# A change to a kernel

A Trainium2 kernel in raw Bass for eight cores. Each change is traced through the code before it is run; then its result is given, and at the end why.

## The inputs

From the reference program:

~~~python
kernel_name = 'mk_hybrid_d1_jaxref_r4_8f8ef9'
~~~

The reference program's inputs, by name, type and shape, before any split over the cores:

~~~text
L0_attn_a_x: float32 [8, 1024, 256]
L0_attn_a_wq: float32 [256, 256]
L0_attn_a_wk: float32 [256, 256]
L0_attn_a_wv: float32 [256, 256]
L0_attn_a_wo: float32 [256, 256]
L0_attn_a_wg1: float32 [256, 128]
L0_attn_a_wg2: float32 [128, 256]
L0_attn_a_norm_w: float32 [256]
L0_attn_b_Wq: float32 [256, 256]
L0_attn_b_bq: float32 [256]
L0_attn_b_Wk: float32 [256, 256]
L0_attn_b_bk: float32 [256]
L0_attn_b_Wv: float32 [256, 256]
L0_attn_b_bv: float32 [256]
L0_attn_b_Wo: float32 [256, 256]
L0_attn_b_bo: float32 [256]
L0_ffn_w_gate: float32 [704, 256]
L0_ffn_w_up: float32 [704, 256]
L0_ffn_w_down: float32 [256, 704]
~~~

## The kernel

This version passes the check below. Parts that the changes do not touch are left out, as marked.

~~~python
import numpy as np
from contextlib import ExitStack
import concourse.bass as bass
from concourse import mybir
F32 = mybir.dt.float32
BF16 = mybir.dt.bfloat16
I32 = mybir.dt.int32
ALU = mybir.AluOpType
ACT = mybir.ActivationFunctionType
AX = mybir.AxisListType
P = 128
D = 256
KD = D // P
INNER = 704
# ... lines 15 to 21 left out
class Sems:
    def __init__(self, nc, ctx, prefix):
        self.nc, self.ctx, self.prefix, self.made = nc, ctx, prefix, {}
    def __getitem__(self, name):
        if name not in self.made:
            self.made[name] = self.ctx.enter_context(self.nc.semaphore(f"{self.prefix}_{name}"))
# ... lines 28 to 36 left out
        self.name, self.made, self.n, self.data = name, made, n, data
# ... lines 38 to 44 left out
        self.nc, self.done, self.q = nc, done, q
# ... lines 46 to 113 left out
FFN_SEMS = ("stats", "moments", "rstd", "xn", "x_amax", "x_scale", "x_recip", "x_inv", "x_normed", "x_power", "x_magic", "x_rounded", "xq", "var_eps", "x_shifted", "x", "silu", "up", "h", "h_amax", "h_scale", "h_recip", "h_inv", "h_normed", "x_turned", "h_power", "h_magic", "h_rounded", "hq", "down", "h_turned", "h_shifted", "xqT", "gate", "hqT")
class Front:
    READY = 2
    def __init__(self, nc, ctx, tag, mem, buffers):
        self.nc, self.x, self.minus_half = nc, mem["x"], mem["minus_half"]
        self.done, self.b = Sems(nc, ctx, tag), buffers
        self.x_rows = Quantiser(nc, self.done, Quantised(
            name="x", made="xn", n=D // FP4_BLOCK, data=buffers["xn"], scale=buffers["scale"], inv=buffers["inv"],
            magic=buffers["magic"], out=buffers["xq"]))
    def statistics(self, dve, j):
        p, done = j % 2, self.done
# ... lines 125 to 130 left out
        p, done, rstd = j % 2, self.done, self.b["rstd"]
# ... lines 132 to 137 left out
    def normalise(self, dve, j):
        p, done = j % 2, self.done
        dve.wait_ge(done["rstd"], j + 1)
        if j >= 2:
            dve.wait_ge(done["xq"], j - 1)
        self.nc.vector.tensor_scalar(self.b["xn"][:, p, :], self.x[:, j, :], self.b["mv"][:, p, 0:1],
                                     self.b["rstd"][:, p, :], ALU.subtract, ALU.mult).then_inc(done["xn"], 1)
def front_buffers(sb):
    return {"stats": sb("stats", [P, 2, 6]), "mv": sb("mv", [P, 2, 2]), "rstd": sb("rstd", [P, 2, 1]),
            "xn": sb("xn", [P, 2, D]), "scale": sb("scale", [P, 2, D // FP4_BLOCK]),
            "inv": sb("inv", [P, 2, D // FP4_BLOCK]), "magic": sb("magic", [P, 2, D]), "xq": sb("xq", [P, 2, D])}
# ... lines 149 to 155 stand in the diff
    HALF = INNER // 2
    x = mem["x"]
    with ExitStack() as ctx:
        done = front.done
        def sb(name, shape, dt=F32):
            return ctx.enter_context(nc.sbuf_tensor(f"{tag}_{name}", shape, dt))
        def ps(name, shape, dt=F32):
            return ctx.enter_context(nc.psum_tensor(f"{tag}_{name}", shape, dt))
        def there(j):
            return 0 <= j < tiles
# ... lines 166 to 172 stand in the diff
        hinv = sb("hinv", [P, 2, HB])
        hmagic = sb("hmagic", [P, 2, INNER])
        hq = sb("hq", [P, 2, INNER])
# ... lines 176 to 183 stand in the diff
            return ap.rearrange("p (a n) -> p a n", a=2)
        X = front.x_rows
        H = Quantiser(nc, done, Quantised(name="h", made="h", n=HB, data=h, scale=hscale, inv=hinv, magic=hmagic,
                                          out=hq))
        LEFT, RIGHT = slice(0, 4 * P), slice(4 * P, INNER)
        def in_parts(j):
            return not attention and j == tiles - 1
        def ahead(j):
            return front.READY <= j < tiles
        if attention:
            proj = Projection(sb, ps, done, attention)
            proj.free_banks = [ap[:, a, :] for ap in (gate_ps, up_ps) for a in range(2)]
            last_slot, tail_end = TAIL_SLOT, tiles + ROWS_LAG
        else:
            proj, last_slot, tail_end = None, tiles + 2, tiles + 2
        if proj:
            unit_banks = [hT_ps[:, 0:4, :].rearrange("p n t -> p (n t)"), hT_ps[:, 4:8, :].rearrange("p n t -> p (n t)"),
                          shared_ps[:, :, :].rearrange("p a n -> p (a n)"), proj.misc[:, :], up_ps[:, 0, :],
                          up_ps[:, 1, :]]
        @block.sync
        def _(sp):
            if proj:
                sp.wait_ge(done["x_turned"], 1)
                sp.wait_ge(done["xqT"], 1)
                sp.wait_ge(done["stats"], front.READY + 1)
                sp.wait_ge(done["var_eps"], front.READY + 1)
                old.clear(sp)
                sp.sem_inc(attention["cleared"], 1)
            for n, (to, source) in enumerate(stores):
                sp.wait_ge(done["x"], tiles * (n + 1) // len(stores))
                sp.dma_start(to, source).then_inc(stored, 16)
            if stores:
                sp.wait_ge(stored, 16 * len(stores))
        @block.vector
        def _(dve):
            V = nc.vector
            def gated(j, p):
                dve.wait_ge(done["silu"], j + 1)
                dve.wait_ge(done["up"], j + 1)
# ... lines 223 to 268 left out
            def slot(t, p):
                if proj and t == 2:
                    dve.wait_ge(attention["cleared"], 1)
# ... lines 272 to 303 left out
            def first_maxima(units):
                for u in units:
                    ph, i, hh, half = UNITS[u]
                    dve.wait_ge(attention["done"]["unit"], u + 1)
                    V.tensor_reduce(attention["maxes"][:, ph, hh, i % HALF_TILES, half:half + 1],
                                    unit_banks[u % len(unit_banks)][:, 0:unit_keys(i, half)[0]], AX.X,
                                    ALU.max).then_inc(attention["done"]["unit_max"], 1)
# ... lines 311 to 336 left out
        def _(pool):
# ... lines 338 to 368 left out
            def slot(t, p):
                if proj and t == 2:
                    pool.wait_ge(attention["cleared"], 1)
# ... lines 372 to 395 left out
        def _(act):
            A = nc.scalar.activation
            def project_turned(c):
# ... lines 399 to 401 left out
                A(proj.xnT[:, :, :], proj.bank_turned(c, "x")[:, 0:KD, :], ACT.Copy).then_inc(done["p_xnT"], 1)
            def project_qk_out(c):
# ... lines 404 to 406 left out
                A(proj.qk[:, c % 2, :], proj.bank(c, "qk"), ACT.Copy).then_inc(done["p_qk_out"], 1)
            def project_v_out(c):
                act.wait_ge(done["p_v_mm"], c + 1)
                A(attention["V"][:, c, 0:HEADS_B * VW].rearrange("p (h n) -> p h n", n=VW)[:, :, 0:DH],
                  proj.by_head(proj.bank(c, "v")[:, 0:D]), ACT.Copy).then_inc(done["p_v_out"], 1)
# ... lines 412 to 414 left out
            def project_first_part(c):
# ... lines 416 to 418 left out
                for a in range(2):
                    last = A(proj.copies(c, a, 0), copied(proj.whole(c, a), a, 0), ACT.Copy)
                last.then_inc(done["p_part0"], 1)
            def project_second_part(c):
                act.wait_ge(done["p_rest"], c + 1)
                for a in range(2):
                    last = A(proj.copies(c, a, 1), copied(proj.left(a), a, 1), ACT.Copy)
                last.then_inc(done["p_part1"], 1)
            def project_rows_out(t, n):
# ... lines 428 to 431 left out
                A(proj.rows_of(c, n), proj.rows_bank(c, n), ACT.Copy).then_inc(done["p_rows_s"], 1)
            def slot(t, p):
                if proj and t == 2:
                    act.wait_ge(attention["cleared"], 1)
                if there(t + 1):
                    act.wait_ge(done["gate"], t + 2)
                    if t + 1 >= 2:
                        act.wait_ge(done["h"], t)
                    A(halves(silu[:, 1 - p, :]), gate_ps[:, :, 0:HALF], ACT.Silu).then_inc(done["silu"], 1)
                project_rows_out(t, 0)
                turned_first = proj and t == tiles
                if proj and there(t - PARTS_LAG) and not turned_first:
                    project_first_part(t - PARTS_LAG)
                if in_parts(t - 1):
                    act.wait_ge(done["h_turned_left"], 1)
                    act.wait_ge(done["down"], t - 2)
                    A(hqT[:, 1 - p, 0:4, :], hT_ps[:, 0:4, :], ACT.Copy).then_inc(done["hqT_left"], 1)
                    act.wait_ge(done["h_turned"], t)
                    A(hqT[:, 1 - p, 4, :], hT_ps[:, 4, :], ACT.Copy)
                    A(hqT[0:tail, 1 - p, 5, :], hT_ps[0:tail, 5, :], ACT.Copy).then_inc(done["hqT"], 1)
                elif there(t - 1):
                    act.wait_ge(done["h_turned"], t)
                    if t - 1 >= 2:
                        act.wait_ge(done["down"], t - 2)
# ... lines 456 to 462 stand in the diff
                    A(xqT[:, p, :, :], xT_ps, ACT.Copy).then_inc(done["xqT"], 1)
                if turned_first:
                    project_turned(t - MATMUL_LAG)
                    project_first_part(t - PARTS_LAG)
                project_rows_out(t, 1)
# ... lines 468 to 488 left out
            enter(act)
            in_slots(slot, front.READY - 4, last_slot)
            in_slots(tail_slot, last_slot, tail_end)
        @block.tensor
        def _(pe):
            def project(out, wT, p, a):
                for k in range(KD):
                    last = nc.tensor.matmul(out[:, a, 0:HALF], xqT[:, p, k, :],
# ... lines 497 to 499 left out
            def project_turn_rows(t, n):
# ... lines 501 to 507 left out
                else:
                    pe.wait_ge(done["silu"], tiles)
                a, first = n // 2, n % 2 * HEADS_ROWS
                for e in range(HEADS_ROWS):
                    last = nc.tensor.transpose(proj.rows_bank(c, n)[:, e, :], proj.parts[
                        :, c % 2, a, first + e, :, :].rearrange("p s d -> p (s d)"), mem["ident_b"][:, :])
                last.then_inc(done["p_rows_turned"], 1)
            def project_qk(c):
# ... lines 516 to 518 left out
                for k in range(KD):
                    nc.tensor.matmul(proj.bank(c, "qk"), proj.xnT[:, k, :], proj.w["qkv"][:, k, 0:2 * D],
                                     start=k == 0, stop=False)
                nc.tensor.matmul(proj.bank(c, "qk"), mem["ones_rows"][:, :], proj.w["bias"][:, 0:2 * D],
                                 start=False, stop=True).then_inc(done["p_qk_mm"], 1)
            def project_v(c):
                pe.wait_ge(done["p_v_out"] if proj.alone(c) else done["p_qk_out"], c + (not proj.alone(c)))
                for k in range(KD):
                    nc.tensor.matmul(proj.bank(c, "v")[:, 0:D], proj.xnT[:, k, :],
                                     proj.w["qkv"][:, k, 2 * D:3 * D], start=k == 0, stop=False)
                nc.tensor.matmul(proj.bank(c, "v")[:, 0:D], mem["ones_rows"][:, :], proj.w["bias"][:, 2 * D:3 * D],
                                 start=False, stop=True).then_inc(done["p_v_mm"], 1)
            def project_turn_x(c):
# ... lines 532 to 536 left out
                if proj.alone(c):
                    pe.wait_ge(done["silu"], tiles)
                    pe.wait_ge(done["h"], tiles)
                for k in range(KD):
                    last = nc.tensor.transpose(proj.bank_turned(c, "x")[:, k, :], proj.xn[:, c % 2, k * P:(k + 1) * P],
                                               ident[:, :])
                last.then_inc(done["p_x_turned"], 1)
# ... lines 544 to 550 stand in the diff
                    for a in range(2):
                        last = project(gate_ps, wgT, 1 - p, a)
                    last.then_inc(done["gate"], 1)
                    if t + 1 >= 1:
                        pe.wait_ge(done["h"], t + 1)
                    project(up_ps, wuT, 1 - p, 0)
                project_turn_rows(t, 0)
                if there(t - 1):
# ... lines 559 to 563 left out
                        pe.wait_ge(done["hqT"], t - 1)
                    for k in range(HK):
                        if in_parts(t - 1) and k == 4:
                            last.then_inc(done["h_turned_left"], 1)
                            pe.wait_ge(done["hq"], t)
                        rows = tail if k == HK - 1 else P
# ... lines 570 to 576 stand in the diff
                    if there(t - 2):
                        pe.wait_ge(done["x"], t - 1)
                    for k in range(KD):
                        last = nc.tensor.transpose(xT_ps[:, k, :], xq[:, p, k * P:(k + 1) * P],
                                                   ident[:, :])
                    last.then_inc(done["x_turned"], 1)
# ... lines 583 to 585 left out
                if there(t + 1):
                    project(up_ps, wuT, 1 - p, 1).then_inc(done["up"], 1)
# ... lines 588 to 590 left out
                if there(t - 1):
# ... lines 592 to 595 left out
                    pe.wait_ge(done["xqT"], min(t + 3, tiles))
# ... lines 597 to 608 left out
            def first_unit(u):
                ph, i, hh, half = UNITS[u]
                keys, masked = unit_keys(i, half)
                if u == 0:
                    pe.wait_ge(attention["filled"], 2 * 16)
                    pe.wait_ge(done["p_rows_v"], proj.emptied(HALF_TILES - 1, 2))
                    pe.wait_ge(done["p_rows_s"], ROW_GROUPS * 2)
                if u < len(unit_banks):
                    name = ("hqT", "hqT", "x", "p_xnT", "p_qk_out", "p_v_out")[u]
                    pe.wait_ge(done[name], tiles)
                else:
                    pe.wait_ge(attention["done"]["unit_max"], u - len(unit_banks) + 1)
                bank, h = unit_banks[u % len(unit_banks)], PHASES[ph][1] * GROUP + hh
                nc.tensor.matmul(bank[:, 0:keys], attention["QT"][:, 0, h, i * P:(i + 1) * P],
                                 attention["KT"][:, h, 0:keys], start=True, stop=False)
                nc.tensor.matmul(bank[:, keys - P:keys], mem["ident_b"][:, :], proj.w["mask_q"][:, :], start=False,
                                 stop=True).then_inc(attention["done"]["unit"], 1)
# ... lines 626 to 640 left out
BATCH, CHUNKS = 1, 8
CORES = 8
HEADS_A = 2
# ... lines 644 to 685 left out
def gla_phase(nc, block, done, mem, tag, tiles, w, loads, lent, held, attention, front):
    x = mem["x"]
    H2 = HEADS_A * P
    with ExitStack() as ctx:
        def sb(name, shape, dt=F32):
            return ctx.enter_context(nc.sbuf_tensor(f"{tag}_{name}", shape, dt))
        def ps(name, shape, dt=F32):
            return ctx.enter_context(nc.psum_tensor(f"{tag}_{name}", shape, dt))
        def there(j):
            return 0 <= j < tiles
        def hands_on(j):
            return j < tiles - 1
        ident, ident_b, minus_half = mem["ident"], mem["ident_b"], mem["minus_half"]
# ... lines 699 to 712 left out
        gate = sb("gate", [P, DEEP, D])
# ... lines 714 to 722 left out
        att = sb("att", [P, DEEP, HEADS_A, P])
# ... lines 724 to 775 left out
        def direct_blocks(i):
            L = LEVELS[i]
            at = (LEVELS[i] - LEVELS[DIRECT[0]]) * HEADS_A
            bank = score_ps[:, 1, at:at + HEADS_A * L].rearrange("p (h n) -> p h n", h=HEADS_A)
# ... lines 780 to 789 left out
        def _(sp):
# ... lines 791 to 798 left out
            for n, (name, order) in enumerate((("KT", "p h t -> p (h t)"), ("QT", "p a h t -> p (a h t)"))):
                if name == "QT":
                    sp.wait_ge(done["w_turned"], len(groups))
                sp.dma_start(attention[name][ROWS:P].rearrange(order).bitcast(F32),
                             loads["fills"][n]).then_inc(attention["filled"], 16)
        @block.vector
        def _(dve):
# ... lines 806 to 852 left out
            def query_level(j, p, i):
# ... lines 854 to 858 left out
                L = LEVELS[i - 1]
# ... lines 860 to 864 left out
            def take_diagonal(j, p):
# ... lines 866 to 870 left out
                V.tensor_tensor(att[:, p, :, :], diag_ps, eye2[:, :, :], ALU.mult).then_inc(done["att_diag"], 1)
            def take_level(j, p, i):
                L = LEVELS[i]
# ... lines 874 to 876 left out
                dve.wait_ge(done["att_diag" if i == 0 else "att%d" % (i - 1)], j + 1)
                V.copy_predicated(halves(att[:, p, :, :].rearrange("p h n -> p (h n)"), L)[:, :, 1, :],
                                  mask[:, i, :, :].rearrange("p h (b l) -> p (h b) l", l=L),
                                  level_ps(i).rearrange("p h (b l) -> p (h b) l", l=L)
                                  ).then_inc(done["att%d" % i], 1)
            def gate_output(j, p):
                dve.wait_ge(done["o_sum"], j + 1)
                dve.wait_ge(done["gate"], j + 1)
# ... lines 885 to 892 left out
            def split_bias():
                rows, to = loads["bias"], attention["w"]["bias"]
                dve.wait_ge(*loads["att"])
# ... lines 896 to 934 left out
            def weights_powers(n):
# ... lines 936 to 938 left out
                c, _, size = piece(n)
# ... lines 940 to 947 left out
            def weights(t, stage):
# ... lines 949 to 1028 left out
            dve.wait_ge(loads["ident"], 16)
            for hd in range(HEADS_A):
                V.tensor_copy(eye2[:, hd, :], ident[:, :]).then_inc(done["eye"], 1)
# ... lines 1032 to 1037 left out
        def _(pool):
            G = nc.gpsimd
            def constants():
# ... lines 1041 to 1045 left out
                G.memset(mem["ones_rows"][:], 1.0).then_inc(done["made"], 1)
# ... lines 1047 to 1049 left out
                pool.wait_ge(loads["ident"], 16)
                G.tensor_copy(ident_b[:], ident[:]).then_inc(done["made"], 1)
# ... lines 1052 to 1062 left out
            def key_level(j, p, i):
                L = LEVELS[i - 1]
# ... lines 1065 to 1093 left out
            def fill_values():
                G.memset(attention["V"][:], 0.0).then_inc(done["v_filled"], 1)
# ... lines 1096 to 1146 left out
        def _(act):
            A = nc.scalar.activation
            def keys_out(j, p):
# ... lines 1150 to 1153 left out
                A(ksT[:, p, :], ksT_ps, ACT.Copy).then_inc(done["kT"], 1)
            def normalise(j, p):
                act.wait_ge(done["rstd"], j + 1)
                if j >= DEEP:
                    act.wait_ge(done["x_turned"], j - DEEP + 1)
# ... lines 1159 to 1164 left out
            def weights_roundings(n):
# ... lines 1166 to 1171 left out
                A(magic, magic, ACT.Copy, bias=ROUND, scale=ROUND).then_inc(done["w_magic"], 1)
            def normed_out(j, p):
                act.wait_ge(done["x_turned"], j + 1)
                if j >= DEEP:
                    act.wait_ge(done["vg"], j - DEEP + 1)
                A(xnT[:, p, :, :], xT_ps, ACT.Copy).then_inc(done["xnT"], 1)
            def gates(j, p):
# ... lines 1179 to 1191 left out
                A(f[:, p, :], kk[:, p, :], ACT.Copy, bias=1.0, scale=-1.0).then_inc(done["f"], 1)
# ... lines 1193 to 1201 left out
                A(flip[:, p, :], flip[:, p, :], ACT.Copy, bias=1.0, scale=-2.0).then_inc(done["flip"], 1)
            def values_out(j, p):
# ... lines 1204 to 1207 left out
                A(g1[:, p, :], g1_ps, ACT.Copy).then_inc(done["g1"], 1)
                A(v[:, p, :], v_ps, ACT.Copy).then_inc(done["v"], 1)
                act.wait_ge(done["v"], j + 1)
                A(vb[:, p, :], v[:, p, :], ACT.Copy).then_inc(done["vb"], 1)
            def output_gate(j, p):
# ... lines 1213 to 1215 left out
                A(gate[:, p, :], g2_ps, ACT.Sigmoid).then_inc(done["gate"], 1)
# ... lines 1217 to 1232 left out
            def output_added(j):
                act.wait_ge(done["out"], j + 1)
                A(x[:, j, :], out_ps, ACT.Copy).then_inc(done["x"], 1)
# ... lines 1236 to 1243 left out
            def next_state(j):
# ... lines 1245 to 1247 left out
                A(state_s[:, 0, :, :], u_ps[:, 1, :, :], ACT.Copy).then_inc(done["state"], 1)
            def take_direct(j, p, i):
                L = LEVELS[i]
# ... lines 1251 to 1253 left out
                last.then_inc(done["att%d" % i], 1)
# ... lines 1255 to 1305 left out
        def _(pe):
            mm = nc.tensor.matmul
            def turn_x(j, p):
                pe.wait_ge(done["xn"], j + 1)
                if j == 0:
                    pe.wait_ge(loads["ident"], 16)
# ... lines 1312 to 1315 left out
                last.then_inc(done["x_turned"], 1)
            def diagonal(j, p):
# ... lines 1318 to 1320 left out
                pe.wait_ge(done["gate"], j + 1)
# ... lines 1322 to 1326 left out
            def scores(j, p, i):
                L = LEVELS[i]
                if i == LATE:
                    if j >= 1:
                        pe.wait_ge(done["att%d" % (NL - 1)], j)
                elif i == 0:
                    if j >= 1:
                        pe.wait_ge(done["att%d" % (LATE - 1)], j)
                else:
                    pe.wait_ge(done["att%d" % (i - 1)], j + 1)
# ... lines 1337 to 1364 left out
            def outputs(j, p):
                pe.wait_ge(done["qs%d" % NL], j + 1)
                pe.wait_ge(done["att%d" % (NL - 1)], j + 1)
# ... lines 1368 to 1413 left out
            def project_gate(j, p):
                pe.wait_ge(done["v"], j + 1)
                mm(g2_ps, g1[:, p, :], w["g2"][:, :], start=True, stop=True).then_inc(done["g2"], 1)
            def turn_output(j, p):
                pe.wait_ge(done["on"], j + 1)
                for k in range(KD):
                    last = nc.tensor.transpose(oT_ps[:, k, :], o[:, p, k * P:(k + 1) * P], ident[:, :])
                last.then_inc(done["o_turned"], 1)
            def project_output(j, p):
                pe.wait_ge(done["oT"], j + 1)
                pe.wait_ge(done["xnT"], min(j + 5, tiles))
                for k in range(KD):
                    mm(out_ps, oT[:, p, k, :], w["o"][:, k, :], start=k == 0, stop=False)
                mm(out_ps, ident[:, :], x[:, j, :], start=False, stop=True).then_inc(done["out"], 1)
            def turn_weights(n):
                if n == 0:
                    pe.wait_ge(done["w_quantised"], WEIGHT_PIECES)
                    pe.wait_ge(done["q0"], tiles)
                if n == 1:
                    pe.wait_ge(done["gate"], tiles)
# ... lines 1434 to 1486 left out
HEADS_B, DH = 16, 16
TILES_B = 8
SEQ = TILES_B * P
HALF_TILES = TILES_B // 2
# ... lines 1491 to 1497 left out
GROUP = 4
GROUPS = HEADS_B // GROUP
QHALF = 512
# ... lines 1501 to 1511 left out
SCORE_RING, UNIT_RING = 3, 3
PHASES = [(qh, g) for qh in range(2) for g in range(GROUPS)]
# ... lines 1514 to 1519 left out
UNITS = [(ph,) + u for ph in range(len(PHASES)) for u in phase_units(ph)]
# ... lines 1521 to 1575 left out
class Projection:
    def __init__(self, sb, ps, done, attention):
        self.w, self.done = attention["w"], done
# ... lines 1579 to 1589 left out
        self.misc = ps("p_misc", [P, 512])
# ... lines 1591 to 1594 left out
    def bank(self, c, use):
        if self.alone(c) and use != "x":
            return self.free_banks[2] if use == "qk" else self.free_banks[3][:, 0:D]
        return self.misc[:, :] if use == "qk" else self.misc[:, 0:D]
    def bank_turned(self, c, use):
        return self.bank(c, use).rearrange("p (n t) -> p n t", t=P)
# ... lines 1601 to 1625 left out
    def rows_bank(self, c, n):
        return self.free_banks[n % 2][0:ROWS, :].bitcast(BF16).rearrange("p (h t) -> p h t", t=P)
    def rows_of(self, c, n):
        a, first = n // 2, n % 2 * HEADS_ROWS
        heads = slice(first, first + HEADS_ROWS)
        if a == 0:
# ... lines 1632 to 1638 stand in the diff
        def sb(name, shape, dt=F32):
            return ctx.enter_context(nc.sbuf_tensor(f"{tag}_{name}", shape, dt))
        def ps(name, shape, dt=F32):
            return ctx.enter_context(nc.psum_tensor(f"{tag}_{name}", shape, dt))
        ident, ident_b = mem["ident"], mem["ident_b"]
        NMAX = GROUP * HALF_TILES
        maxes = attention["maxes"]
        minus_max = sb("minus_max", [P, NMAX])
        max_parts = sb("max_parts", [P, 2, NMAX], BF16)
        max_rows = sb("max_rows", [2 * NMAX, P], BF16)
        PT = sb("PT", [P, 2, GROUP, QHALF])
        OT = sb("OT", [P, QHALF])
        recip = sb("recip", [P, 4, GROUP])
        att = sb("att", [P, TILES_B, D])
        attT = sb("attT", [P, 2, KD, P])
        ST = ps("ST", [P, SCORE_RING, 512])
        MX = ps("MX", [P, UNIT_RING, 512])
        OT_ps = ps("OT_ps", [P, 512])
        misc = ps("misc", [P, 512])
# ... lines 1658 to 1666 stand in the diff
        @block.sync
        def _(sp):
            enter(sp)
            for ph, (qh, g) in enumerate(PHASES):
                sp.wait_ge(done["max_rows"], ph + 1)
                sp.dma_start(QT[ROWS:ROWS + 2, qh, g * GROUP:(g + 1) * GROUP, :].rearrange(
                    "s h (i q) -> s (h i) q", q=P), max_rows[:, :]).then_inc(done["max_in"], 16)
        @block.vector
        def _(dve):
            VE = nc.vector
            def max_units(units):
                for u in units:
                    ph, i, hh, half = UNITS[u]
                    dve.wait_ge(done["unit"], u + 1)
                    VE.tensor_reduce(maxes[:, ph, hh, i % HALF_TILES, half:half + 1],
                                     MX[:, u % UNIT_RING, 0:unit_keys(i, half)[0]], AX.X,
                                     ALU.max).then_inc(done["unit_max"], 1)
            def max_end(ph):
                dve.wait_ge(done["unit_max"], UNITS_END[ph])
# ... lines 1686 to 1696 left out
            def divide_half(ph):
                qh, g = PHASES[ph]
                dve.wait_ge(done["OT_turned"], ph + 1)
                turned = misc[:, :].rearrange("p (i h n) -> p i h n", i=4, h=GROUP)
                VE.reciprocal(recip[:, :, :], turned[:, :, :, DH]).then_inc(done["recip"], 1)
                dve.wait_ge(done["recip"], ph + 1)
                VE.tensor_tensor(
# ... lines 1704 to 1706 left out
                    ALU.mult).then_inc(done["att"], 1)
            def add_output(c):
                if c == 0:
                    dve.wait_ge(done["biased"], TILES_B)
# ... lines 1711 to 1740 left out
        def _(pool):
# ... lines 1742 to 1747 left out
            for j in range(front.READY):
                front.x_rows.round_all(pool, j)
        @block.scalar
        def _(act):
            A = nc.scalar.activation
            def take_half(ph):
# ... lines 1754 to 1756 left out
                A(OT[:, :], OT_ps[:, :], ACT.Copy).then_inc(done["OT"], 1)
            def rows_out(ph):
# ... lines 1759 to 1761 left out
                A(max_rows[:, :], misc_max, ACT.Copy).then_inc(done["max_rows"], 1)
            def turned_out(c):
# ... lines 1764 to 1766 left out
                A(attT[:, c % 2, :, :], turn_bank(c)[:, 0:D].rearrange("p (k t) -> p k t", t=P),
                  ACT.Copy).then_inc(done["attT"], 1)
            enter(act)
            rows_out(0)
            for m, (ph, s) in enumerate(STEPS):
                cs = first_query(m)
                for hh in range(GROUP):
# ... lines 1774 to 1777 left out
                        act.wait_ge(done["weighted"], m - 1)
                    A(PT[:, m % 2, hh, cs:QHALF], ST[:, (GROUP * m + hh) % SCORE_RING, cs:QHALF],
                      ACT.Exp, scale=SCALE_B).then_inc(done["exp"], 1)
                if m in MAX_STEPS[1:]:
                    rows_out(MAX_STEPS.index(m, 1))
# ... lines 1783 to 1788 stand in the diff
        def _(pe):
            mm = nc.tensor.matmul
            def max_unit(u):
                ph, i, hh, half = UNITS[u]
                keys, masked = unit_keys(i, half)
                at, k_first = i % HALF_TILES * P, half * QHALF
                if u >= UNIT_RING:
                    pe.wait_ge(done["unit_max"], u - UNIT_RING + 1)
                h = PHASES[ph][1] * GROUP + hh
                last = mm(MX[:, u % UNIT_RING, 0:keys], QT[:, PHASES[ph][0], h, at:at + P],
                          KT[:, h, k_first:k_first + keys], start=True, stop=not masked)
                if masked:
                    last = mm(MX[:, u % UNIT_RING, keys - P:keys], ident_b[:, :], w["mask_q"][:, :],
# ... lines 1802 to 1812 left out
            def scores(m, hh):
# ... lines 1814 to 1819 left out
                if n >= SCORE_RING:
                    pe.wait_ge(done["exp"], n - SCORE_RING + 1)
# ... lines 1822 to 1829 left out
            def weigh(m):
# ... lines 1831 to 1836 left out
                for hh in range(GROUP):
                    at = (g * GROUP + hh) * VW
                    last = mm(OT_ps[hh * 32:(hh + 1) * 32, cs:QHALF], V[:, kt, at:at + VCOLS],
                              PT[:, m % 2, hh, cs:QHALF], start=kt == 0, stop=kt == HALF_TILES * (qh + 1) - 1)
                last.then_inc(done["weighted"], 1)
            def turn_half(ph):
                pe.wait_ge(done["OT"], ph + 1)
                wait_misc("finish", ph)
                for i in range(4):
                    last = nc.tensor.transpose(misc_turned[:, i, :], OT[:, i * P:(i + 1) * P], ident[:, :])
                last.then_inc(done["OT_turned"], 1)
            def turn_output(c):
                pe.wait_ge(done["att"], GROUPS * (c // HALF_TILES + 1))
                if c < HALF_TILES:
                    wait_misc("turn", c)
                elif c < HALF_TILES + 2:
                    pe.wait_ge(done["unit_max"], len(UNITS))
                else:
                    pe.wait_ge(done["attT"], c - 1)
                for k in range(KD):
                    last = nc.tensor.transpose(turn_bank(c)[:, k * P:(k + 1) * P], att[:, c, k * P:(k + 1) * P],
                                               ident[:, :])
                last.then_inc(done["att_turned"], 1)
            def project_output(c):
                if c < HALF_TILES:
                    wait_misc("out", c)
                else:
                    pe.wait_ge(done["exp"], GROUP * len(STEPS))
                    pe.wait_ge(done["attT"], c + 1)
                    if c >= HALF_TILES + 2:
                        pe.wait_ge(done["x_sum"], c - 1)
                for k in range(KD):
# ... lines 1869 to 1874 stand in the diff
                max_unit(u)
            for hh in range(GROUP):
                scores(0, hh)
            for m, (ph, s) in enumerate(STEPS):
                units = list(step_units(m))
                def next_unit():
                    if units:
                        max_unit(units.pop(0))
                for hh in range(SCORE_RING):
# ... lines 1884 to 1888 left out
                if m in OUT_STEPS:
                    turn_output(OUT_STEPS.index(m))
                if m - 1 in OUT_STEPS:
                    project_output(OUT_STEPS.index(m - 1))
                weigh(m)
                if s == 0 and ph > 0:
                    turn_half(ph - 1)
                for hh in range(SCORE_RING, GROUP):
                    next_unit()
                    if m + 1 < len(STEPS):
# ... lines 1899 to 1910 stand in the diff
    with ExitStack() as ctx:
        def sb(name, shape, dt=F32):
            return ctx.enter_context(nc.sbuf_tensor(name, shape, dt))
        def sem(name):
            return ctx.enter_context(nc.semaphore(name))
        x = sb("x_all", [P, BATCH * CHUNKS, D])
        mem = {"x": x, "ident": sb("ident", [P, P]), "ident_b": sb("ident_b", [P, P], BF16),
               "minus_half": sb("minus_half", [P, 1]), "ones_rows": sb("ones_rows", [3, P], BF16)}
        ffn_shapes = (("wgT", (P, KD, INNER)), ("wuT", (P, KD, INNER)), ("wdT", (P, HK, D)))
        ffn_w = [sb(n, list(s)) for n, s in ffn_shapes]
        x_loaded, ident_loaded = {j: sem("x_loaded%d" % j) for j in (0, 2)}, sem("ident_loaded")
        rows_loaded = {n: sem("rows_loaded_" + n) for n in ("gate", "up", "down")}
        gla_loaded = {use: sem("gla_loaded_" + use) for use in ("qk", "vg", "out")}
        att_loaded, masks_loaded, stored = sem("att_loaded"), sem("masks_loaded"), sem("stored")
# ... lines 1925 to 1930 left out
        att_w = {"qkv": wt("qkv", [P, KD, 3 * D]), "bias": wt("bias", [3, 3 * D], BF16),
                 "cos": wt("cos", [P, TILES_B, DH]), "sin": wt("sin", [P, TILES_B, DH]),
                 "wo": wt("wo", [P, KD, D]), "bo": wt("bo", [P, D]),
                 "mask_q": wt("mask_q", [P, P], BF16), "mask_k": wt("mask_k", [P, P], BF16)}
        attention = {"w": att_w, "QT": sb("att_QT", [P, 2, HEADS_B, QHALF], BF16),
                     "KT": sb("att_KT", [P, HEADS_B, SEQ], BF16),
                     "V": sb("att_V", [P, TILES_B, (HEADS_B - 1) * VW + VCOLS]),
                     "filled": sem("att_filled"), "cleared": sem("gla_cleared")}
        fronts = front_buffers(lambda name, shape: sb("front_" + name, shape))
        front1 = Front(nc, ctx, "ffn1", mem, fronts)
        front1.done.reserve(FFN_SEMS)
        block = ctx.enter_context(nc.Block())
        gla_sems = ctx.enter_context(ExitStack())
        gla_done = Sems(nc, gla_sems, "gla")
        def gla_over(engine):
            engine.wait_ge(gla_done["w_turned"], len(weight_groups(ffn_w)))
            engine.wait_ge(gla_done["x"], BATCH * CHUNKS)
            engine.wait_ge(front1.done["xq"], front1.READY)
            engine.wait_ge(front1.done["x_rounded"], front1.READY)
            engine.wait_ge(att_loaded, 16 * len(att_loads))
        with ExitStack() as first_half:
            def early(name, shape):
                return first_half.enter_context(nc.sbuf_tensor(name, list(shape), F32))
# ... lines 1954 to 1972 left out
            first = [(mem["ident"][:], consts["ident"], ident_loaded), (x[:, 0:2, :], by_tile[:, 0:2, :], x_loaded[0])]
            first += [(dst, src, gla_loaded[use]) for dst, src, use in gla_loads[0:5]]
            weight_rows = []
            for t, (n, m) in enumerate((("gate", f["gate"]), ("up", f["up"]))):
                weight_rows += [(rows[:, t * HK * D:(t * HK + HK - 1) * D].rearrange("p (r k) -> p r k", k=D),
                                 m[0:full, :].rearrange("(r p) k -> p r k", p=P), rows_loaded[n]),
                                (rows[0:tail, (t * HK + HK - 1) * D:(t + 1) * HK * D], m[full:INNER, :], rows_loaded[n])]
            weight_rows += [(rows[:, 2 * HK * D:].rearrange("p (r k) -> p r k", k=INNER), by_rows(f["down"]),
                             rows_loaded["down"])]
            weight_rows.insert(4, (x[:, 2:BATCH * CHUNKS, :], by_tile[:, 2:BATCH * CHUNKS, :], x_loaded[2]))
# ... lines 1983 to 1985 left out
            rows_of_piece = {0: (rows_loaded["gate"], 32), HK * D // WEIGHT_PIECE: (rows_loaded["up"], 32),
                             2 * HK * D // WEIGHT_PIECE: (rows_loaded["down"], 16)}
            loads = {"bias": bias, "att": (att_loaded, 16 * len(att_loads)), "masks": masks_loaded, "score_masks": masks,
                     "later_counts": [(att_loaded, 16 * len(att_loads))], "x": x_loaded, "rows": rows_of_piece,
                     "gla": gla_loaded, "ident": ident_loaded,
# ... lines 1991 to 1995 left out
            gla_phase(nc, block, gla_done, mem, "gla", BATCH * CHUNKS, w, loads, lent, ffn_w, attention, front1)
        gla_sems.close()
        att_done = Sems(nc, ctx, "att")
        attention["done"] = att_done
        attention["maxes"] = sb("att_maxes", [P, len(PHASES), GROUP, HALF_TILES, 2])
        ffn_phase(nc, block, mem, "ffn1", CHUNKS, ffn_w, front1, gla_over, attention, gla_done)
        front2 = Front(nc, ctx, "ffn2", mem, fronts)
        def ffn1_over(engine):
            d = front1.done
            engine.wait_ge(d["p_rows_turned"], ROW_GROUPS * TILES_B)
            engine.wait_ge(d["p_rows_v"], ROWS_BY_VECTOR)
            engine.wait_ge(d["p_rows_s"], ROW_GROUPS * TILES_B - ROWS_BY_VECTOR)
            engine.wait_ge(d["p_sinq"], TILES_B)
            engine.wait_ge(attention["filled"], 2 * 16)
        def attention_over(engine):
            engine.wait_ge(att_done["out"], TILES_B)
# ... lines 2012 to 2020 stand in the diff
    inv_freq = (1.0 / 10000.0 ** (np.arange(0, DH, 2, dtype=np.float32) / DH)).astype(np.float32)
    angle = (np.arange(SEQ, dtype=np.float32)[:, None] * inv_freq).astype(np.float32).astype(np.float64)
    cos, sin = np.cos(angle), np.sin(angle)
    by_tile = lambda t: np.ascontiguousarray(
        t.reshape(TILES_B, P, DH).transpose(1, 0, 2).astype(np.float32))
    row, col = np.arange(P)[:, None], np.arange(P // 2)
    levels = np.stack([(row >= 2 * L * (col // L)) & (row < 2 * L * (col // L) + L) for L in LEVELS], axis=1)
    return {
        "ident": eye,
# ... lines 2030 to 2063 left out
~~~

## The check

Each version is built for the chip and then run in the instruction-level simulator with its race detector on. The run must end, and the outputs must be finite and agree with the reference within bounds. A version can fail by a data race, a semaphore race, a deadlock, NaN or inf, wrong values, a read of memory that it has not written, or a refusal by the build. The simulator fills memory that was never written with NaN and refuses most reads of bytes that still belong to an earlier tile.

## Change 1, to the kernel above

~~~diff
--- before.py
+++ after.py
@@ -149,7 +149,8 @@
 def in_slots(slot, first, end, unroll=2):
     for t in range(first, end):
         slot(t, t % unroll)
-def ffn_phase(nc, block, mem, tag, tiles, weights, front, enter, attention=None, old=None, stores=(), stored=None):
+def ffn_phase(nc, block, mem, tag, tiles, weights, front, enter, attention=None, old=None, stores=(), stored=None,
+              begun=None):
     HB = INNER // FP4_BLOCK
     HK = -(-INNER // P)
     tail = INNER - (HK - 1) * P
@@ -166,7 +167,7 @@
         ident, minus_half = mem["ident"], mem["minus_half"]
         wgT, wuT, wdT = weights
         xq = front.b["xq"]
-        xqT = sb("xqT", [P, 2, KD, P])
+        xqT = begun["xqT"] if begun else sb("xqT", [P, 2, KD, P])
         silu = sb("silu", [P, 2, INNER])
         h = sb("h", [P, 2, INNER])
         hscale = sb("hscale", [P, 2, HB])
@@ -176,8 +177,12 @@
         hqT = sb("hqT", [P, 2, HK, P])
         gate_ps = ps("gate_ps", [P, 2, 512])
         up_ps = ps("up_ps", [P, 2, 512])
-        hT_ps = ps("hT_ps", [P, 8, P])
-        shared_ps = ps("shared_ps", [P, 2, D])
+        if begun:
+            shared_ps, _ = ps("shared_ps", [P, 2, D]), ps("unused", [P, 512])
+            hT_ps = ps("hT_ps", [P, 8, P])
+        else:
+            hT_ps = ps("hT_ps", [P, 8, P])
+            shared_ps = ps("shared_ps", [P, 2, D])
         xT_ps = shared_ps[:, 0, :].rearrange("p (k n) -> p k n", k=KD)
         down_ps = shared_ps[:, 1, :]
         def halves(ap):
@@ -456,7 +461,7 @@
                     A(hqT[:, 1 - p, 0:HK - 1, :], hT_ps[:, 0:HK - 1, :], ACT.Copy)
                     A(hqT[0:tail, 1 - p, HK - 1, :], hT_ps[0:tail, HK - 1, :],
                       ACT.Copy).then_inc(done["hqT"], 1)
-                if there(t + 2):
+                if there(t + 2) and not (begun and t == -2):
                     act.wait_ge(done["x_turned"], t + 3)
                     if t + 2 >= 2:
                         act.wait_ge(done["up"], t + 1)
@@ -544,7 +549,7 @@
             def slot(t, p):
                 if proj and t == 2:
                     pe.wait_ge(attention["cleared"], 1)
-                if there(t + 1):
+                if there(t + 1) and not (begun and t == -1):
                     pe.wait_ge(done["xqT"], t + 2)
                     if t + 1 >= 1:
                         pe.wait_ge(done["silu"], t + 1)
@@ -570,7 +575,7 @@
                         last = nc.tensor.transpose(hT_ps[0:rows, k, :],
                                                    hq[:, 1 - p, k * P:k * P + rows], ident[:, :])
                     last.then_inc(done["h_turned"], 1)
-                if there(t + 2):
+                if there(t + 2) and not (begun and t == -2):
                     pe.wait_ge(done["xq"], t + 3)
                     if t + 2 >= 1:
                         pe.wait_ge(done["xqT"], t + 2)
@@ -1632,7 +1637,7 @@
             at = c % HALF_TILES * P
             return self.rows[0][0:ROWS, c // HALF_TILES, heads, at:at + P]
         return self.rows[1][0:ROWS, heads, c * P:(c + 1) * P]
-def attention_phase(nc, block, done, mem, tag, attention, front, enter):
+def attention_phase(nc, block, done, mem, tag, attention, front, enter, begun):
     x = mem["x"]
     w, QT, KT, V = (attention[n] for n in ("w", "QT", "KT", "V"))
     with ExitStack() as ctx:
@@ -1658,9 +1663,12 @@
         misc_turned = misc[:, :].rearrange("p (n t) -> p n t", t=P)
         misc_max = misc[0:2 * NMAX, 0:P // 2].bitcast(BF16)
         def turn_bank(c):
-            return misc[:, :] if c < HALF_TILES else MX[:, c % 2, :]
+            return misc[:, :] if c < HALF_TILES or c % 2 else MX[:, 2, :]
         def out_bank(c):
-            return misc[:, 0:D] if c < HALF_TILES else ST[:, c % 2, 0:D]
+            if c < HALF_TILES:
+                return misc[:, 0:D]
+            return MX[:, 0, 0:D] if c % 2 else OT_ps[:, 0:D]
+        next_xT = MX[:, 1, 0:D].rearrange("p (k n) -> p k n", k=KD)
         def first_query(m):
             ph, kt = STEPS[m]
             return max(0, kt * P - PHASES[ph][0] * QHALF)
@@ -1783,6 +1791,8 @@
                 if m in OUT_STEPS:
                     turned_out(OUT_STEPS.index(m))
             take_half(len(PHASES) - 1)
+            act.wait_ge(front.done["x_turned"], 1)
+            A(begun["xqT"][:, 0, :, :], next_xT, ACT.Copy).then_inc(front.done["xqT"], 1)
             for c in range(HALF_TILES, TILES_B):
                 turned_out(c)
         @block.tensor
@@ -1869,6 +1879,18 @@
                     last = mm(out_bank(c), attT[:, c % 2, k, :], w["wo"][:, k, :], start=k == 0,
                               stop=k == KD - 1)
                 last.then_inc(done["out"], 1)
+            def next_turn_x():
+                pe.wait_ge(front.done["xq"], 1)
+                pe.wait_ge(done["unit_max"], len(UNITS))
+                for k in range(KD):
+                    last = nc.tensor.transpose(next_xT[:, k, :], front.b["xq"][:, 0, k * P:(k + 1) * P], ident[:, :])
+                last.then_inc(front.done["x_turned"], 1)
+            def next_project(weight, bank, a):
+                half = INNER // 2
+                for k in range(KD):
+                    last = mm(ST[:, bank, 0:half], begun["xqT"][:, 0, k, :],
+                              begun[weight][:, k, a * half:(a + 1) * half], start=k == 0, stop=k == KD - 1)
+                return last
             enter(pe)
             turn_maxima(0)
             for u in range(UNITS_END[0], EARLY_UNITS):
@@ -1899,12 +1921,18 @@
                         scores(m + 1, hh)
                 while units:
                     next_unit()
+            next_turn_x()
             turn_half(len(PHASES) - 1)
+            pe.wait_ge(front.done["xqT"], 1)
+            next_project("gate", 0, 0)
             turn_output(HALF_TILES)
+            turn_output(HALF_TILES + 1)
+            next_project("gate", 1, 1).then_inc(front.done["gate"], 1)
             for c in range(HALF_TILES, TILES_B):
-                if c + 1 < TILES_B:
-                    turn_output(c + 1)
                 project_output(c)
+                if c + 2 < TILES_B:
+                    turn_output(c + 2)
+            next_project("up", 2, 0)
 def hybrid_block(nc, x_in, out, a, b, f, consts):
     HK = -(-INNER // P)
     tail = INNER - (HK - 1) * P
@@ -2012,9 +2040,10 @@
             engine.wait_ge(att_done["attT"], TILES_B)
             engine.wait_ge(att_done["x_sum"], TILES_B)
             engine.wait_ge(att_done["biased"], TILES_B)
-        attention_phase(nc, block, att_done, mem, "att", attention, front2, ffn1_over)
+        begun = {"xqT": sb("ffn2_xqT", [P, 2, KD, P]), "gate": ffn_w[0], "up": ffn_w[1]}
+        attention_phase(nc, block, att_done, mem, "att", attention, front2, ffn1_over, begun)
         ffn_phase(nc, block, mem, "ffn2", CHUNKS, ffn_w, front2, attention_over, None, None,
-                  [(out[c * P:(c + 1) * P, :], x[:, c, :]) for c in range(CHUNKS)], stored)
+                  [(out[c * P:(c + 1) * P, :], x[:, c, :]) for c in range(CHUNKS)], stored, begun)
 def shape_constants():
     eye = np.eye(P, dtype=np.float32)
     after = np.triu(np.ones((P, P), np.float32), 1) * MASKED
~~~

### Trace

1. Hunks in order.
 - `ffn_phase` gains `begun=None`.
 - `xqT` comes from `begun` when given.
 - With `begun`, PSUM is allocated as gate, up, shared, `unused`, hT.
 - ACT skips the xT copy at t=-2.
 - PE skips gate and up half 0 at t=-1, and the x transpose at t=-2.
 - `attention_phase` gains `begun`.
 - `turn_bank` and `out_bank` move for c>=4, and `next_xT` is `MX[:, 1, 0:D]`.
 - ACT copies `next_xT` to xqT slot 0 after the last `take_half`.
 - PE gains `next_turn_x` and `next_project`, and a reordered tail.
 - The caller allocates `ffn2_xqT` and passes `begun` to both phases.

2. PSUM map, taking allocation in order from a freed space. Attention: ST banks 0-2, MX 3-5, OT_ps 6, misc 7. ffn2: gate_ps is [P,2,512] fp32, banks 0-1; up_ps 2-3; shared_ps is 2*256*4 = 2048 bytes, bank 4; unused 5; hT_ps is 8*128*4 = 4096 bytes, banks 6-7. The total is eight. `ST[:, 0]` and `ST[:, 1]` coincide with the two gate halves, `ST[:, 2]` with `up_ps[:, 0]`, and `MX[:, 1, 0:D]` with `xT_ps`. The missing half, `up_ps[:, 1]`, is bank 3, still written by ffn2 itself. The mapping fits.

3. Does the skipped work match slot for slot? At t=-2, p=0, the removed copy was into `xqT[:, 0]`; the new one writes `begun["xqT"][:, 0, :, :]`. At t=-1, p=1, so 1-p=0, and `project(up_ps, wuT, 1 - p, 1)` reads slot 0. Counts: x_turned 1, xqT 1, gate 1, each from the same engine as before. At t=-1 tile 1 goes on: PE waits xq>=2 and xqT>=1, ACT waits x_turned>=2, Silu waits gate>=1. No count shifts. The PE waits that went with the removed blocks (xq>=1, xqT>=1) reappear in `next_turn_x` and before `next_project`.

4. Is `up` half 0 published? It has no increment, but half 1 follows on PE with `.then_inc(done["up"], 1)`. The Trainium skill's TensorE page says matmuls start and complete in program order, so one increment on a later matmul covers the earlier ones. The same reasoning covers gate half 0 by the increment on gate half 1.

5. Is bank 4 free when `next_turn_x` writes it? `pe.wait_ge(done["unit_max"], len(UNITS))` means DVE has read every unit in MX. PE wrote those units itself. ACT then reads it under x_turned>=1. ffn2's tile 1 transpose waits xqT>=1, which follows that read. Closed on both sides.

6. Are the ST banks free for gate half 0? It stands before `project_output(4)`, whose `pe.wait_ge(done["exp"], GROUP * len(STEPS))` is therefore not yet reached. PE has, however, passed `pe.wait_ge(done["OT"], ph + 1)` with ph=7 in `turn_half`. OT 8 comes from `take_half(7)`, issued on ACT after every `A(PT...)` Exp. ACT's queue is strict FIFO, so the increment on that later copy covers the earlier Exps; the matmuls of the last `weigh` also read PT for every hh, so their wait on exp must cover those reads. That wait line is left out. The data dependency of the passing code requires it, since PT cannot be multiplied before its Exp has landed. `ST[:, 2]` is written last, after the explicit exp wait.

7. Transpose banks. c=4 uses `MX[:, 2]`: unit_max complete is waited. c=5 uses misc: its wait names only unit_max and `att` >= 4*(5//4+1) = 8. att=8 is incremented by the tensor_tensor of `divide_half(7)`, which consumes the transposed OT in misc; the reciprocal before it was itself waited. Earlier misc users were cleared by `wait_misc("finish", 7)`. c=6 waits attT>=5, which is `turned_out(4)`, the reader of `MX[:, 2]`. c=7 waits attT>=6, the reader of misc at c=5. All four are ordered.

8. Output banks. c=4 writes OT_ps: OT>=8 was met, so `take_half(7)` has read it. c=5 writes `MX[:, 0]`: unit_max complete. c=6 waits x_sum>=5, hence `add_output(4)` has read bank 6. c=7 waits x_sum>=6, hence bank 3 is read. The `add_output` body is left out; `out_bank(c)` keeps its [P, D] shape.

9. Tail order on PE. Old: turn 4, 5, project 4, turn 6, project 5, turn 7, project 6, 7. New: turn 4, turn 5, gate half 1, project 4, turn 6, project 5, turn 7, project 6, project 7, up half 0. The turn/project sequence is the same, so the attT slot protocol is unaffected.

10. Deadlock between PE and ACT? ACT: `take_half(7)`, wait x_turned, copy, `turned_out(4)`. PE: `next_turn_x`, `turn_half(7)` needing OT 8, then wait xqT 1. `take_half(7)` depends on the finished weighing, before all of these. No ring.

11. The harder question: does xq>=1 arrive while PE stands before `turn_half(7)`? Pool issues `round_all(pool, 0)` after its left-out lines, and DVE must run the front of tile 0. If DVE does that only after `divide_half(7)`, which needs OT_turned 8, PE would hang. Tile 0's x needs only `add_output(0)`, and `project_output(0)` sits in the step after an OUT_STEP, within the STEPS loop. The DVE placement is left out. No printed line makes a cycle, so this stays an open risk rather than a finding.

12. Operands and memory. `xq`, `ident`, `xqT` and the weights are fp32; transposes go to fp32 PSUM; N is 352, within a bank; each gate half has its own bank and starts with `start=k == 0`, so no open group is cleared. ACT reading PSUM into SBUF is legal. `ffn2_xqT` costs 2*2*128*4 = 2048 bytes and replaces ffn2's own; attention grows by 2 KiB, with its PT at 16 KiB, OT 2, att 8 and attT 2, against ffn1's silu, h, hmagic and hq at 5.5 KiB each plus hqT at 6 and a Projection. The name is allocated once, since ffn2 skips its own. Its bytes were ffn1's; ACT and PE pass `enter` first.

13. ffn2's entry. `attention_over` waits out, attT, x_sum and biased at 8, so banks 3, 6 and 7 are drained before ffn2 reuses them. Banks 0-2 carry live results and nothing else writes them until the next gate, which waits silu>=1 and writes banks 0-1, and the next up half 0, which waits h>=1 and writes bank 2.

14. Weighing. The riskiest new access is gate half 0 into `ST[:, 0]` ahead of the explicit exp wait, closed by OT>=8 through the weighing; the riskiest wait is xq>=1 before `turn_half(7)`, whose producer's place is not printed. Nothing printed fails, so a pass is forecast, with a hang as the main alternative.

Verdict before the run: it passes the check (chance of passing: 75 in 100).

### Result

The version read memory that it had not written, or went out of bounds.

~~~text
RuntimeError: Attempt to read data for psum tensor ffn2_gate_ps (id: 17) accessed memory that's potentially conflicting with
  - att_ST (line 1647, 
~~~

## Trying a fix

The message names the reader first: the PSUM tensor `ffn2_gate_ps`. Its bytes conflict with `att_ST`; the number 1647 belongs to `att_ST`, and the rest is cut. The only printed read of `gate_ps` is ACT's Silu. At t=-1 it takes both halves, but change 1 removed ffn2's own gate matmuls for that slot. `next_project` wrote them through `ST[:, 0]` and `ST[:, 1]`. The banks coincide, as step 2 counts, but the tensors do not: the bytes still belong to `att_ST`, so the read through a later allocation is refused. `ST[:, 2]`, read later as `up_ps[:, 0]`, has the same slip. One repair is to supply one PSUM allocation that outlives both phases. `up_ps` spans banks 2 and 3, the latter in MX, so ST and MX must both be views of it; six banks then leave two for `hT_ps`, and shared takes bank 4.

~~~diff
--- before.py
+++ after.py
@@ -176,11 +176,10 @@
         hq = sb("hq", [P, 2, INNER])
         hqT = sb("hqT", [P, 2, HK, P])
-        gate_ps = ps("gate_ps", [P, 2, 512])
-        up_ps = ps("up_ps", [P, 2, 512])
+        gate_ps = begun["banks"][:, 0:2, :] if begun else ps("gate_ps", [P, 2, 512])
+        up_ps = begun["banks"][:, 2:4, :] if begun else ps("up_ps", [P, 2, 512])
+        hT_ps = ps("hT_ps", [P, 8, P])
         if begun:
-            shared_ps, _ = ps("shared_ps", [P, 2, D]), ps("unused", [P, 512])
-            hT_ps = ps("hT_ps", [P, 8, P])
+            shared_ps = begun["banks"][:, 4, :].rearrange("p (a n) -> p a n", a=2)
         else:
-            hT_ps = ps("hT_ps", [P, 8, P])
             shared_ps = ps("shared_ps", [P, 2, D])
         xT_ps = shared_ps[:, 0, :].rearrange("p (k n) -> p k n", k=KD)
@@ -1657,6 +1656,6 @@
         att = sb("att", [P, TILES_B, D])
         attT = sb("attT", [P, 2, KD, P])
-        ST = ps("ST", [P, SCORE_RING, 512])
-        MX = ps("MX", [P, UNIT_RING, 512])
+        ST = begun["banks"][:, 0:SCORE_RING, :]
+        MX = begun["banks"][:, SCORE_RING:SCORE_RING + UNIT_RING, :]
         OT_ps = ps("OT_ps", [P, 512])
         misc = ps("misc", [P, 512])
@@ -2041,5 +2040,6 @@
             engine.wait_ge(att_done["x_sum"], TILES_B)
             engine.wait_ge(att_done["biased"], TILES_B)
-        begun = {"xqT": sb("ffn2_xqT", [P, 2, KD, P]), "gate": ffn_w[0], "up": ffn_w[1]}
+        begun = {"xqT": sb("ffn2_xqT", [P, 2, KD, P]), "gate": ffn_w[0], "up": ffn_w[1],
+                 "banks": ctx.enter_context(nc.psum_tensor("begun_banks", [P, 6, 512], F32))}
         attention_phase(nc, block, att_done, mem, "att", attention, front2, ffn1_over, begun)
         ffn_phase(nc, block, mem, "ffn2", CHUNKS, ffn_w, front2, attention_over, None, None,
~~~

The gate and up halves are now written and read as parts of one live allocation, so their bytes change no owner. PSUM totals eight banks in each phase: six shared plus `OT_ps` and `misc`, or six plus the two of `hT_ps`. Addresses and waits stay as traced. ACT reached the Silu behind `attention_over`, so the hang feared in step 11 is unlikely. What remains is a left-out line that needs ST or MX as a tensor, or a race hidden so far. Chance of passing: 86 in 100.

The patched version passed the check.

The run confirms that the views of one allocation satisfy the check and that step 11's hang does not occur in this order; a chip was not tried. The patch only quiets the check: banks, instructions and waits stay the same, and nothing of the change is given up. "The only printed read of `gate_ps`" holds for ffn2 alone: in ffn1, `project_rows_out` also reads it through `proj.free_banks`. The read of `up_ps[:, 0]` in ffn2 that the try counts on stands in left-out lines. "Must both be views" holds only while `up_ps`, ST and MX each stay one tensor.

## Why change 1 failed

The rule is the check's own: it refuses "most reads of bytes that still belong to an earlier tile", and it goes by the tensor that wrote the bytes, not by address alone. Before the change, `ffn_phase` wrote both gate halves through its own `gate_ps` at t=-1, ahead of the first Silu in that same slot, so the reused banks changed owner first.

On a chip the failing version would likely read the right values (not run): PSUM is addressed physically, and the Trainium skill's PSUM page says data persists until overwritten. Waits on `gate` and `up` order the handover. Only the checker objects, on the printed lines.

The trace in hindsight. Step 2 went wrong at "The mapping fits": coincidence of address was taken as identity of tensor. Under this check a tensor's bytes have to be written through that tensor, or a view of it, before most reads of them.

Steps 3 and 4 counted semaphores for the skipped projections and did not ask through which tensor tile 0's gate reaches the Silu. Step 12 noted that `ffn2_xqT` is allocated once, which makes it one shared tensor, and did not ask the same of the PSUM banks. Step 14's "Nothing printed fails" is therefore false: the printed lines already showed a tile-0 read of `gate_ps` with no write through that tensor before it.

Step 11's possible hang did not occur in the patched version, which leaves that order unchanged.

To carry over. When one phase leaves a result in PSUM or SBUF for a later phase, check that both reach it through the same tensor or views of it: under this checker most reads through a newly allocated tensor at the same bytes are refused until it is written itself, whatever the addresses and semaphores say.
